# A change to a kernel

A Trainium2 kernel in raw Bass. Each change is traced through the code before it is run; then its result is given, and at the end why.

## The inputs

From the reference program:

~~~python
kernel_name = 'mk_macaron_d2_jaxref_r8_692c98'
~~~

The reference program's inputs, by name, type and shape:

~~~text
L0_attn_x: float32 [4, 1024, 128]
L0_attn_Wi: float32 [128, 128]
L0_attn_bi: float32 [128]
L0_attn_Wh: float32 [128, 128]
L0_attn_bh: float32 [128]
L0_ffn_w_up: float32 [512, 128]
L0_ffn_w_down: float32 [128, 512]
L1_attn_guidance_trajectories: float32 [64, 128]
L1_ffn_attn_mask: bool [512, 512]
L1_ffn_Wg: float32 [128, 16]
L1_ffn_Wq: float32 [16, 128, 64]
L1_ffn_bq: float32 [16, 64]
L1_ffn_Wkv: float32 [16, 128, 128]
L1_ffn_bkv: float32 [16, 128]
L1_ffn_Wo: float32 [16, 64, 128]
L1_ffn_bo: float32 [128]
L1_ffn_ln_g: float32 [128]
L1_ffn_ln_b: float32 [128]
~~~

## The kernel

This version passes the check below. Parts that the changes do not touch are left out, as marked.

~~~python
import math
from contextlib import ExitStack
import concourse.bass as bass
from concourse import mybir
fp32 = mybir.dt.float32
fp16 = mybir.dt.float16
bf16 = mybir.dt.bfloat16
ALU = mybir.AluOpType
ACT = mybir.ActivationFunctionType
P = 128
BATCH = 4
TIME = 1024
D = 128
FF = 512
BLOCKS = FF // P
STEPS = P // BATCH
TILES = TIME * BATCH // P
# ... lines 18 to 21 left out
MAG_EPS = 1e-6
# ... lines 23 to 25 left out
LO = 2048.0
def build(nc, x, wup_t, wdown_t, wi_t, wh_t, b_i, b_h, guides, ln_g, ln_b, ident32, ident16, diag_mask,
          window_mats, window_eps, out):
    ctx = ExitStack()
    with ctx:
        def sb(name, shape, dt=fp32):
            return ctx.enter_context(nc.sbuf_tensor(name, shape, dt))
# ... lines 33 to 38 left out
        down_w = sb("down_w", [P, BLOCKS * D], fp16)
        wh_parts = sb("wh_parts", [P, 3, P], bf16)
        wh_low = sb("wh_low", [P, P], fp16)
        wi_parts = sb("wi_parts", [P, 3, P], bf16)
# ... lines 43 to 46 left out
        id32 = sb("id32", [P, P])
        id16 = sb("id16", [P, P], fp16)
# ... lines 49 to 59 left out
        w32 = sb("w32", [P, 2, FF])
        wtmp = sb("wtmp", [P, 2, FF])
        absum = sb("absum", [P, 2])
        warm = sb("warm", [P, 1])
        thr = sb("thr", [P, 4])
        rw32 = sb("rw32", [P, 2, P])
        rtmp = sb("rtmp", [P, 2, P])
# ... lines 67 to 76 left out
        guess = [sb(f"guess{i}", [P, P], fp16) for i in range(2)]
        h_lo = [sb(f"h_lo{i}", [P, P], fp16) for i in range(2)]
        h_near = [sb(f"h_near{i}", [P, P], fp16) for i in range(2)]
        xi16 = sb("xi16", [P, P], fp16)
        F = {}
        for s in ("pre", "post"):
            F[s] = dict(
                bn=sb(s + "_bn", [P, 6]), mv=sb(s + "_mv", [P, 3]), sd=sb(s + "_sd", [P, 2]),
# ... lines 85 to 87 left out
                g_parts=sb(s + "_g_parts", [P, BLOCKS, 2, P], fp16), junk=sb(s + "_junk", [P, 2 * P]),
                ss=sb(s + "_ss", [P, 1]), rms=sb(s + "_rms", [P, 1]), rden=sb(s + "_rden", [P, 1]),
                rs=sb(s + "_rs", [P, 1]))
        ln_bn, ln_mv, ln_r = sb("ln_bn", [P, 6]), sb("ln_mv", [P, 3]), sb("ln_r", [P, 1])
        xn = sb("xn", [P, D])
        xn_hi, xn_lo = sb("xn_hi", [P, P], fp16), sb("xn_lo", [P, P], fp16)
        x1 = [sb(f"x1_{i}", [P, D]) for i in range(2)]
        x2 = [sb(f"x2_{i}", [P, D]) for i in range(2)]
# ... lines 96 to 98 left out
        N1 = dict(bn=sb("n1_bn", [P, 6]), mv=sb("n1_mv", [P, 3]), r=sb("n1_r", [P, 1]), t=sb("n1_t", [P, D]),
                  xb=sb("n1_xb", [P, D]))
        N2 = dict(bn=sb("n2_bn", [P, 6]), mv=sb("n2_mv", [P, 3]), r=sb("n2_r", [P, 1]), t=sb("n2_t", [P, D]),
                  xb=sb("n2_xb", [P, D]))
        e_bn, e_mv, e_r = sb("e_bn", [P, 6]), sb("e_mv", [P, 3]), sb("e_r", [P, 1])
# ... lines 104 to 109 stand in the diff
        unit = sb("unit", [P, D])
        u_hi, u_lo = sb("u_hi", [P, P], fp16), sb("u_lo", [P, P], fp16)
        th, omt, rec, ex = (sb(n, [P, P]) for n in ("th", "omt", "rec", "ex"))
        ex_hi, ex_lo = sb("ex_hi", [P, P], fp16), sb("ex_lo", [P, P], fp16)
# ... lines 114 to 117 left out
        Z = [bank("Z0"), bank("Z1")]
        HF = bank("HF")
        U = [bank("U0"), bank("U1")]
        ZP = bank("ZP")
        DN = bank("DN")
        TA = bank("TA")
        down_bank = {"pre": DN, "post": U[0]}
        T, A, T_pre = TA[:, 0:P], TA[:, 2 * P:2 * P + D + 1], DN[:, 0:P]
        S = {}
# ... lines 127 to 130 left out
        for n in ("lnbn", "lnmv", "lnve", "lnr", "xn", "xnT", "xnhi", "xnlo", "hT", "x2",
                  "n1bn", "n1mv", "n1ve", "n1r", "n1t", "n1xb", "x4", "ebn", "emv", "eve", "er", "emb",
                  "shift", "diff", "mag2", "mag", "magc", "irec", "imag", "mw", "c1", "unit", "unitT",
                  "uhi", "ulo", "dots", "th", "omt", "rec0", "rec1", "ex", "exhi", "exlo", "infl", "rsum", "c2",
                  "vn", "v", "vhi", "vlo", "win", "wden", "wrec", "wscale", "x5", "n2bn", "n2mv", "n2ve", "n2r",
# ... lines 136 to 142 stand in the diff
        near_ready, zp_ready, guess_ready = S["near"], S["zp"], S["guess"]
        block = ctx.enter_context(nc.Block())
        def after(eng, name, n):
            if isinstance(n, int) and n <= 0:
                return
            eng.wait_ge(S[name], n)
        def tile_of(t):
            return X[:, bass.ds(t * D, D)]
# ... lines 151 to 156 left out
        def after_recurrence():
# ... lines 158 to 160 left out
            for k in range(STEPS):
                placed.append((k, TILES, "last", k))
                placed.append((behind_first(k), TILES, "traj", k))
                placed.append((43 + k, TILES + 1, "last", k))
                placed.append((k + (31 if k <= 10 else 29), TILES + 1, "traj", k))
                placed.append((60 + k, TILES + 2, "last", k))
# ... lines 167 to 172 stand in the diff
            return min(r + 2, TILES) if isinstance(r, int) else r + 2
        @block.sync
        def _(sp):
            def moves(r, par, k, only=None):
# ... lines 177 to 183 stand in the diff
                        sp.dma_start(emb_before[0:BATCH, :], emb[par][0:BATCH, :]).then_inc(S["shift"], 16)
                if k == 12 and traj and r - 1 < TILES:
                    after(sp, "diff", n_b)
                    sp.dma_start(emb_before[0:BATCH, :], emb[par][P - BATCH:P, :]).then_inc(S["shift"], 16)
                if k == 10 and last:
                    after(sp, "x6", n_c)
                    sp.sem_inc(S["passed_sp"], 1)
                    sp.dma_start(out[bass.ds(row, P), :], X[:, bass.ds(col, D)]).then_inc(S["stored"], 16)
            sp.dma_start(X[:, 0:D], x[0:P, :]).then_inc(S["in_x0"], 16)
            sp.dma_start(w32[:, 0, :], wup_t).then_inc(S["in_up"], 16)
            sp.dma_start(id32[:], ident32).then_inc(S["in_id"], 16)
            sp.dma_start(w32[:, 1, :].rearrange("p (b d) -> p b d", b=BLOCKS),
                         wdown_t.rearrange("(b p) d -> p b d", p=P)).then_inc(S["in_down"], 16)
            sp.dma_start(rw32[:, 0, :], wi_t).then_inc(S["in_r"], 16)
            sp.dma_start(rw32[:, 1, :], wh_t).then_inc(S["in_r"], 16)
# ... lines 199 to 201 left out
            for c in range(4):
# ... lines 203 to 205 left out
                if c == 0:
                    sp.dma_start(id16[:], ident16).then_inc(S["in_i16"], 16)
# ... lines 208 to 223 left out
        def _(pool):
# ... lines 225 to 230 left out
            def bias_parts():
# ... lines 232 to 236 left out
                nc.gpsimd.tensor_tensor(brest[:], bsum[:], bpart[:, 0, :], ALU.subtract).then_inc(S["bsplit"], 1)
# ... lines 238 to 240 left out
                nc.gpsimd.tensor_tensor(bpart[:, 2, :], brest[:], bpart[:, 1, :], ALU.subtract).then_inc(S["bsplit"], 1)
                pool.wait_ge(S["in_id"], 16)
                pool.wait_ge(S["bsplit"], 5)
                for row in range(3):
                    nc.gpsimd.tensor_tensor(bpart[:, row, :], bpart[:, row, :],
                                            id32[:, row:row + 1].to_broadcast([P, P]),
                                            ALU.mult).then_inc(S["bsplit"], 1)
                pool.wait_ge(S["bsplit"], 7)
                nc.gpsimd.tensor_tensor(bias_rows[:], bpart[:, 0, :], bpart[:, 1, :], ALU.add).then_inc(S["bsplit"], 1)
                pool.wait_ge(S["bsplit"], 9)
                nc.gpsimd.tensor_tensor(bias_rows[:], bias_rows[:], bpart[:, 2, :], ALU.add).then_inc(S["biased"], 1)
            def g_low(s, n, half):
                f = F[s]
                after(pool, s + f"g{half}", n)
                b = slice(2 * half, 2 * half + 2)
                nc.gpsimd.tensor_tensor(
                    f["g_parts"][:, b, 1, :], f["g"][:, half * 256:half * 256 + 256].rearrange("p (b c) -> p b c", b=2),
                    f["g_parts"][:, b, 0, :], ALU.subtract).then_inc(S[s + f"glo{half}"], 1)
            def root(dst, src, exponent, need, made, n):
                after(pool, need, n)
                nc.gpsimd.tensor_tensor(dst, src, exponent, ALU.pow).then_inc(S[made], 1)
# ... lines 262 to 268 stand in the diff
                if k == 3 and first:
                    root(F["post"]["sd"][:], F["post"]["mv"][:, 1:3], p_half[:], "postve", "postsd", n_a)
                if k == 4 and traj:
                    root(e_r[:], e_mv[:, 2:3], p_mhalf[:], "eve", "er", n_b)
                if k == 5 and last:
                    after(pool, "x5", n_c)
# ... lines 275 to 304 stand in the diff
                    if r == 1:
                        after(pool, "lnready", 2)
                    after(pool, "posty", n_a)
                    nc.gpsimd.tensor_tensor(N1["xb"][:], x3[:], half_b[:], ALU.add).then_inc(S["n1xb"], 1)
# ... lines 309 to 314 left out
                iteration(r, r % 2)
            for r, stage, k in after_recurrence():
                fill(r, r % 2, k, stage)
        @block.scalar
# ... lines 319 to 334 stand in the diff
            def gelu_high(s, n, half):
                after(act, s + f"up{half}", n)
                nc.scalar.activation(F[s]["g_parts"][:, 2 * half:2 * half + 2, 0, :],
                                     U[half][:, 0:256].rearrange("p (b c) -> p b c", b=2), ACT.Gelu)
            def gelu_full(s, n, half):
                nc.scalar.activation(F[s]["g"][:, half * 256:half * 256 + 256], U[half][:, 0:256],
                                     ACT.Gelu).then_inc(S[s + f"g{half}"], 1)
# ... lines 342 to 347 stand in the diff
                    gelu_high("pre", n_pre, 0)
                if k == 8 and first:
                    high(F["post"]["a_hi"][:], T, "postxsT", "posta_hi", n_a)
                if k == 9 and pre:
                    gelu_full("pre", n_pre, 0)
                if k == 10 and pre:
                    gelu_high("pre", n_pre, 1)
                if k == 11 and pre:
# ... lines 356 to 362 stand in the diff
                    gelu_full("post", n_a, 0)
                if k == 15 and traj:
                    after(act, "mag", n_b)
                    nc.scalar.activation(mw[:], mag[:], ACT.Tanh, scale=2.0).then_inc(S["mw"], 1)
# ... lines 367 to 372 left out
                if k == 20 and traj:
                    after(act, "dots", n_b)
                    nc.scalar.activation(th[:], A[:, 0:P], ACT.Tanh).then_inc(S["th"], 1)
# ... lines 376 to 387 left out
            act.wait_ge(S["ones"], 1)
# ... lines 389 to 395 left out
        def _(dve):
            def step(r, par, k):
                cols = slice(BATCH * k, BATCH * k + BATCH)
# ... lines 399 to 401 left out
            def stats(dst, src, made):
                nc.vector.bn_stats(dst, src).then_inc(S[made], 1)
            def aggr(dst, src, need, made, n):
                after(dve, need, n)
                nc.vector.bn_aggr(dst, src).then_inc(S[made], 1)
            def add_eps(mv, need, made, n):
                after(dve, need, n)
                nc.vector.tensor_scalar(mv[:, 2:3], mv[:, 1:2], LN_EPS, None, ALU.add).then_inc(S[made], 1)
            def double_norm_eps(mv, need, made, n):
                after(dve, need, n)
                nc.vector.tensor_scalar(mv[:, 2:3], mv[:, 1:2], 1.0 + LN_EPS, LN_EPS * LN_EPS,
                                        ALU.mult, ALU.add).then_inc(S[made], 1)
            def normalise(dst, src, mv, scale, need, made, n):
                after(dve, need, n)
                nc.vector.tensor_scalar(dst, src, mv[:, 0:1], scale, ALU.subtract, ALU.mult).then_inc(S[made], 1)
            def gained(dst, src, mv, need, made, n):
                after(dve, need, n)
                nc.vector.scalar_tensor_tensor(dst, src, mv[:, 0:1], half_g[:], ALU.subtract,
                                               ALU.mult).then_inc(S[made], 1)
            def low(dst, src, hi, need, made, n):
                after(dve, need, n)
                nc.vector.tensor_tensor(dst, src, hi, ALU.subtract).then_inc(S[made], 1)
            def ffn_den(s, n):
                f = F[s]
                after(dve, s + "sd", n)
                nc.vector.scalar_tensor_tensor(f["den"][:], f["sd"][:, 1:2], RMS_EPS, f["sd"][:, 0:1],
                                               ALU.mult, ALU.add).then_inc(S[s + "den"], 1)
            def ffn_scale(s, n):
# ... lines 430 to 435 stand in the diff
                nc.vector.scalar_tensor_tensor(f["junk"][:], down_bank[s][:, P:3 * P], 1.0, dmask[:], ALU.mult, ALU.mult,
                                               accum_out=f["ss"][:]).then_inc(S[s + "ss"], 1)
            def out_den(s, n):
                f = F[s]
                after(dve, s + "rms", n)
                nc.vector.tensor_scalar(f["rden"][:], f["rms"][:], 2.0 / math.sqrt(FF), 2.0 * RMS_EPS,
                                        ALU.mult, ALU.add).then_inc(S[s + "rden"], 1)
            def out_scale(s, n):
                f = F[s]
                after(dve, s + "rden", n)
                nc.vector.reciprocal(f["rs"][:], f["rden"][:]).then_inc(S[s + "rs"], 1)
            def ffn_out(s, n, dst, res):
                f = F[s]
                after(dve, s + "rs", n)
                nc.vector.scalar_tensor_tensor(dst, down_bank[s][:, 0:P], f["rs"][:], res, ALU.mult,
                                               ALU.add).then_inc(S[s + "y"], 1)
            def fill(r, par, k, only=None):
                pre, first, traj, last = stages(r, only)
                n_pre, n_a, n_b, n_c = r + 2, r, r - 1, r - 2
                fp, fa = F["pre"], F["post"]
                pa, pb, pc = 1 - par, par, 1 - par
                prepared = r + 2 < TILES
                if r < 0:
                    if k == 0:
                        stats(fp["bn"][:], tile_of(0), "prebn")
                    if k == 1:
                        aggr(fp["mv"][:, 0:2], fp["bn"][:], "prebn", "premv", 1)
                        add_eps(fp["mv"], "premv", "preve", 1)
                    if k == 3:
                        ffn_den("pre", 1)
                        ffn_scale("pre", 1)
                    if k == 4:
# ... lines 468 to 483 stand in the diff
                    nc.vector.scalar_tensor_tensor(x4[pb][:], N1["t"][:], N1["r"][:], N1["xb"][:], ALU.mult,
# ... lines 485 to 493 stand in the diff
                    if traj:
                        after(dve, "x4", n_b)
                        stats(e_bn[:], x4[pb][:], "ebn")
                    if first:
                        add_eps(fa["mv"], "postmv", "postve", n_a)
                if k == 3:
# ... lines 500 to 506 left out
                    if last:
                        after(dve, "wden", n_c)
                        nc.vector.reciprocal(wrec[:], wden[:]).then_inc(S["wrec"], 1)
                    if traj:
                        add_eps(e_mv, "emv", "eve", n_b)
                    if last:
                        after(dve, "wrec", n_c)
                        nc.vector.tensor_tensor(wscale[:], wrec[:], gscale[:], ALU.mult).then_inc(S["wscale"], 1)
                if k == 4:
                    if pre and r >= 0:
                        low(fp["a_lo"][:], T_pre, fp["a_hi"][:], "prea_hi", "prea_lo", n_pre)
                    if last:
                        after(dve, "wscale", n_c)
                        nc.vector.scalar_tensor_tensor(x5[:], A[:, 0:D], wscale[:], x4[pc][:], ALU.mult,
                                                       ALU.add).then_inc(S["x5"], 1)
                if k == 5:
                    if first:
                        ffn_den("post", n_a)
                    if traj:
                        normalise(emb[pb][:], x4[pb][:], e_mv, e_r[:], "er", "emb", n_b)
                    if first:
# ... lines 528 to 534 stand in the diff
                if k == 7:
                    if last:
                        aggr(N2["mv"][:, 0:2], N2["bn"][:], "n2bn", "n2mv", n_c)
                    if prepared and r >= 0:
                        stats(fp["bn"][:], tile_of(r + 2), "prebn")
                    if last:
                        double_norm_eps(N2["mv"], "n2mv", "n2ve", n_c)
# ... lines 542 to 546 left out
                if k == 9:
                    if first:
                        low(fa["a_lo"][:], T, fa["a_hi"][:], "posta_hi", "posta_lo", n_a)
                    if last:
                        after(dve, "n2t", n_c)
                        after(dve, "n2r", n_c)
                        nc.vector.scalar_tensor_tensor(tile_of(r - 3), N2["t"][:], N2["r"][:], N2["xb"][:], ALU.mult,
# ... lines 554 to 585 stand in the diff
                    low(u_lo[:], unit_bank(r), u_hi[:], "uhi", "ulo", n_b)
                if k == 19 and pre:
                    out_den("pre", n_pre)
                    out_scale("pre", n_pre)
                if k == 20:
                    if pre:
                        ffn_out("pre", n_pre, x1[1 - par][:], tile_of(r + 1))
                    if traj:
                        after(dve, "th", n_b)
                        nc.vector.tensor_scalar(omt[:], th[:], -1.0, 1.0, ALU.mult, ALU.add).then_inc(S["omt"], 1)
                if k == 21 and pre:
# ... lines 597 to 604 stand in the diff
                    after(dve, "vn" if half else "omt", n_b)
                    nc.vector.reciprocal(rec[:, c], omt[:, c]).then_inc(S[f"rec{half}"], 1)
                if k == 23 and pre:
                    normalise(xn[:], x1[1 - par][:], ln_mv, ln_r[:], "lnr", "xn", n_pre)
                if k == 25 and first:
                    sum_squares("post", n_a)
                if k == 26:
                    if pre:
                        low(xn_lo[:], T, xn_hi[:], "xnhi", "xnlo", n_pre)
                    if traj:
                        after(dve, "rec1", n_b)
                        nc.vector.scalar_tensor_tensor(ex[:], th[:], 1.0, rec[:], ALU.add,
                                                       ALU.mult).then_inc(S["ex"], 1)
# ... lines 618 to 623 left out
                if k == 28:
                    if first:
                        ffn_out("post", n_a, x3[:], x2[pa][:])
                    if pre:
                        after(dve, "xi", n_pre)
                        nc.vector.tensor_scalar(xi16[:], Z[1 - par][:, 0:P], HALF_MAX, -HALF_MAX, ALU.min,
                                                ALU.max).then_inc(S["xi16"], 1)
# ... lines 631 to 649 left out
                        double_norm_eps(N1["mv"], "n1mv", "n1ve", n_a)
                if k == 31:
# ... lines 652 to 655 left out
                    if traj:
                        after(dve, "vhi", n_b)
                        nc.vector.scalar_tensor_tensor(v_lo[pb][:], v_hi[pb][:], -LO, v[:], ALU.mult,
                                                       ALU.add).then_inc(S["vlo"], 1)
# ... lines 660 to 668 left out
            def sum_weights(loaded, i):
                dve.wait_ge(S[loaded], 16)
                nc.vector.tensor_reduce(absum[:, i:i + 1], w32[:, i, :], mybir.AxisListType.X, ALU.add,
                                        apply_absolute_value=True).then_inc(S["abs"], 1)
            def ternary_weights(w, i):
                dve.wait_ge(S["thr_sum"], i + 1)
                for sign in (0, 1):
                    nc.vector.tensor_scalar(thr[:, 2 * sign + i:2 * sign + i + 1], (A, HF)[i][:, 0:1],
                                            (0.5 - sign) / (FF * D), None, ALU.mult).then_inc(S["thr"], 1)
                dve.wait_ge(S["thr"], 2 * i + 2)
                nc.vector.tensor_scalar(wtmp[:, i, :], w32[:, i, :], thr[:, 2 + i:3 + i], None,
                                        ALU.is_lt).then_inc(S["below"], 1)
# ... lines 681 to 687 stand in the diff
                nc.vector.tensor_scalar(wh_low[:], rw32[:, 1, :], HALF_MAX, -HALF_MAX, ALU.min,
# ... lines 689 to 704 stand in the diff
                if k == 3:
# ... lines 706 to 717 stand in the diff
                if k == 0:
                    dve.wait_ge(S["in_x"], 48)
                    dve.wait_ge(S["in_c"], 32)
                if k == 10:
                    dve.wait_ge(S["in_g"], 16)
                    dve.wait_ge(S["pads"], 2)
                    nc.vector.tensor_tensor(gwork[:], g32[:], g32[:], ALU.mult).then_inc(S["gprep"], 1)
                if k == 11:
                    dve.wait_ge(S["gprep"], 1)
                    nc.vector.reduce_sum(gsm[:, 0:1], gwork[:], mybir.AxisListType.X).then_inc(S["gprep"], 1)
                if k == 12:
                    nc.vector.reduce_max(gsm[:, 1:2], gwork[:], mybir.AxisListType.X).then_inc(S["gprep"], 1)
                if k == 13:
                    dve.wait_ge(S["in_ln"], 32)
                    nc.vector.tensor_scalar(half_g[:], half_g[:], 0.5, None, ALU.mult).then_inc(S["lnready"], 1)
                    nc.vector.tensor_scalar(half_b[:], half_b[:], 0.5, None, ALU.mult).then_inc(S["lnready"], 1)
                if k == 14:
                    dve.wait_ge(S["gpe"], 1)
                    nc.vector.reduce_max(gone[0:1, 0:1], A[0:1, 0:GUIDES], mybir.AxisListType.X).then_inc(S["gprep"], 1)
                if k == 15:
                    dve.wait_ge(S["gprep"], 4)
                    nc.vector.tensor_scalar(gone[0:1, 1:2], gone[0:1, 0:1], 1.0, None, ALU.max).then_inc(S["gprep"], 1)
                if k == 18:
                    dve.wait_ge(S["gpe"], 2)
                    nc.vector.tensor_copy(gmax2[:], A[:, 64:65]).then_inc(S["gprep"], 1)
                if k == 22:
                    dve.wait_ge(S["gps"], 2)
                    nc.vector.reciprocal(igscale[:], gscale[:]).then_inc(S["gprep"], 1)
                    nc.vector.tensor_scalar(gsm[:, 3:4], gsm[:, 2:3], RMS_EPS, None, ALU.max).then_inc(S["gprep"], 1)
# ... lines 747 to 753 left out
                    nc.vector.tensor_scalar(gwork[:], g32[:], gsm[:, 4:5], None, ALU.mult).then_inc(S["gprep"], 1)
                    nc.vector.tensor_copy(guide_val[0:GUIDES, 0, 0:D], gval[:]).then_inc(S["gprep"], 1)
# ... lines 756 to 763 left out
                    nc.vector.tensor_copy(guide_hat[:, 0, 0:GUIDES], A[:, 0:GUIDES]).then_inc(S["gprep"], 1)
# ... lines 765 to 775 left out
        def _(pe):
            def mm(dst, stationary, moving, start, stop):
                return nc.tensor.matmul(dst, stationary, moving, start=start, stop=stop, skip_group_check=True)
# ... lines 779 to 793 left out
            def ahead_step(r, par, k):
                cols = slice(BATCH * k, BATCH * k + BATCH)
                side, last = before(par, k)
# ... lines 797 to 801 left out
            def low_step(r, par, k):
                cols = slice(BATCH * k, BATCH * k + BATCH)
                side, last = before(par, k)
# ... lines 805 to 807 left out
                pe.wait_ge(hlo_ready, r * STEPS + k)
                loaded(Z[par][:, cols], wh_low[:], h_lo[side][:, last], False, True).then_inc(z_ready, 1)
            def up(s, n, i):
                b, part = i // 2, i % 2
# ... lines 812 to 816 left out
                last = mm(U[b // 2][:, (b % 2) * P:(b % 2) * P + P], up_w[:, b * P:b * P + P], a[:], part == 0,
                          part == 1)
                if i in (3, 7):
                    last.then_inc(S[s + f"up{i // 4}"], 1)
            def down(s, n, i):
                b, part = i // 2, i % 2
                if i in (0, 4):
                    after(pe, s + f"glo{i // 4}", n)
                mm(down_bank[s][:, 0:P], F[s]["g_parts"][:, b, part, :], down_w[:, b * D:b * D + D], i == 0, i == 7)
            def gram(s, b):
                g = F[s]["g_parts"]
                last = mm(down_bank[s][:, P:3 * P], g[:, b, 0, :], g[:, b, :, :].rearrange("p a c -> p (a c)"),
# ... lines 829 to 834 stand in the diff
            def biases(par):
                mm(Z[1 - par][:, 0:P], bias_rows[:], ones16[:], True, False)
            def first_biases(i):
                mm(Z[i][:, 0:P], bias[:], ones32[0:1, :], True, False)
            def input_product(n, par, i):
# ... lines 840 to 843 left out
                last = mm(Z[1 - par][:, 0:P], w, a, False, False)
                if i == 4:
                    last.then_inc(S["xi"], 1)
            def fill(r, par, k, only=None):
                pre, first, traj, last = stages(r, only)
# ... lines 849 to 856 stand in the diff
                    whole = r == 3
                    mm(A, wmats[:, 4 if whole else 0, :], v_hi[pc][:], True, False)
                    done = mm(A, wmats[:, 5 if whole else 1, :], v_lo[pc][:], False, whole)
# ... lines 860 to 863 left out
                if k == 2 and pre:
                    if r == -1:
                        pe.wait_ge(S["in_id"], 16)
                    if r == 1:
                        pe.wait_ge(S["gprep"], 17)
# ... lines 869 to 874 left out
                if k in (5, 6) and pre:
                    if r == -1 and k == 5:
                        pe.wait_ge(S["tern"], 1)
                    for i in range(4):
                        up("pre", r + 2, 4 * (k - 5) + i)
                if k == 7 and first:
                    transpose(F["post"]["xs"][:], "postxs", r, "postxsT", T)
                if k == 10 and first:
                    if r == TILES:
# ... lines 884 to 904 stand in the diff
                    after(pe, "ulo", r - 1)
# ... lines 906 to 919 stand in the diff
                    if r == 0:
# ... lines 921 to 926 stand in the diff
                    input_product(r + 2, par, 4)
                if k == 28 and traj:
                    after(pe, "exlo", r - 1)
# ... lines 930 to 941 stand in the diff
                if r == 0 and k == 16:
                    pe.wait_ge(S["gprep"], 5)
                    mm(A[:, 64:65], ones32[0:1, :], gone[0:1, 1:2], True, True).then_inc(S["gpe"], 1)
                if r == 0 and k == 27:
                    pe.wait_ge(S["gprep"], 11)
                    pe.wait_ge(S["xnlo"], 2)
                    nc.tensor.transpose(A[:, 0:GUIDES], gwork[:], id32[0:GUIDES, 0:GUIDES]).then_inc(S["gpe"], 1)
            def turn(r, par, k):
                opening = r == 0 and k == 0
                if opening:
                    pe.wait_ge(S["in_i16"], 16)
                    input_copy(r, k).then_inc(zp_ready, 1)
# ... lines 954 to 967 left out
def window_constants():
# ... lines 969 to 971 left out
    for to in range(STEPS):
# ... lines 973 to 980 left out
        unit = 10 * max(w - 1, 1)
# ... lines 982 to 1022 left out
~~~

## The check

Each version is built for the chip and then run in the instruction-level simulator with its race detector on. The run must end, and the outputs must be finite and agree with the reference within bounds. A version can fail by a data race, a semaphore race, a deadlock, NaN or inf, wrong values, a read of memory that it has not written, or a refusal by the build. The simulator fills memory that was never written with NaN and refuses most reads of bytes that still belong to an earlier tile.

## Change 1, to the kernel above

~~~diff
--- before.py
+++ after.py
@@ -104,6 +104,7 @@
         emb = [sb(f"emb{i}", [P, D]) for i in range(2)]
         emb_before = sb("emb_before", [P, D])
         diff = sb("diff", [P, D])
+        minus_four, minus_before = sb("minus_four", [P, P]), sb("minus_before", [P, P])
         sq_junk = sb("sq_junk", [P, D])
         mag2, mag, magc, irec, imag = (sb(n, [P, 1]) for n in ("mag2", "mag", "magc", "irec", "imag"))
         mw, c1, c2, rsum = (sb(n, [P, 1]) for n in ("mw", "c1", "c2", "rsum"))
@@ -136,7 +137,7 @@
                   "n2t", "n2xb", "x6",
                   "z", "h", "near", "zp", "guess", "hlo", "xi", "xi16", "stored",
                   "in_x0", "in_x1", "in_x", "in_up", "in_down", "in_id", "in_mask", "in_r", "in_b1", "in_b", "in_g", "in_i16", "in_c", "in_ln",
-                  "split", "abs", "thr_sum", "thr", "tern", "below", "gprep", "gps", "gpe", "ones",
+                  "split", "abs", "abs_down", "vgate", "steps", "shifts", "ghi", "glo", "wcol", "thr_sum", "thr", "tern", "below", "gprep", "gps", "gpe", "ones",
                   "pconst", "bsplit", "biased", "ones16", "lnready", "pads", "passed_sp"):
             S[n] = sem(n)
         z_ready, h_ready, hlo_ready = S["z"], S["h"], S["hlo"]
@@ -167,6 +168,10 @@
             rank = {(TILES, "first"): 0, (TILES, "last"): 1, (TILES, "traj"): 2, (TILES + 1, "last"): 3,
                     (TILES + 1, "traj"): 4, (TILES + 2, "last"): 5}
             return [(r, stage, k) for _, r, stage, k in sorted(placed, key=lambda e: (e[0], rank[e[1], e[2]]))]
+        def mixed(r):
+            return DN[:, 0:P] if r == TILES else x2[1 - r % 2][:]
+        def step_of(r):
+            return U[1][:, 0:P] if r == TILES + 1 else diff[:]
         def unit_bank(r):
             return DN[:, 0:P] if r == TILES + 1 else T
         def pre_count(r):
@@ -177,7 +182,7 @@
                 _, _, traj, last = stages(r, only)
                 n_b, n_c = r - 1, r - 2
                 row, col = (r - 3) * P, (r - 3) * D
-                if k == 6 and traj:
+                if k == 6 and traj and r <= TILES:
                     after(sp, "emb", n_b)
                     sp.dma_start(emb_before[BATCH:P, :], emb[par][0:P - BATCH, :]).then_inc(S["shift"], 16)
                     if r == 2:
@@ -262,7 +267,7 @@
             def fill(r, par, k, only=None):
                 pre, first, traj, last = stages(r, only)
                 n_pre, n_a, n_b, n_c = r + 2, r, r - 1, r - 2
-                if k == (23 if r < 0 else 10) and r + 2 < TILES:
+                if k == (19 if r < 0 else 10) and r + 2 < TILES:
                     root(F["pre"]["sd"][:], F["pre"]["mv"][:, 1:3], p_half[:], "preve", "presd", r + 3)
                 if k == 1 and r < 0:
                     root(F["pre"]["sd"][:], F["pre"]["mv"][:, 1:3], p_half[:], "preve", "presd", n_pre)
@@ -275,30 +280,38 @@
                     nc.gpsimd.tensor_tensor(N2["xb"][:], x5[:], half_b[:], ALU.add).then_inc(S["n2xb"], 1)
                 if k == 7 and last:
                     root(N2["r"][:], N2["mv"][:, 2:3], p_mhalf[:], "n2ve", "n2r", n_c)
-                if k == 9 and pre:
+                if k == 9 and pre and r >= 0:
                     g_low("pre", n_pre, 0)
-                if k == 11 and pre:
+                if k == 11 and pre and r >= 0:
                     g_low("pre", n_pre, 1)
                 if k == 13 and traj:
                     root(mag[:], mag2[:], p_half[:, 0:1], "mag2", "mag", n_b)
-                if k == 14 and first:
+                if k == 14 and first and r < TILES:
                     g_low("post", n_a, 0)
                 if k == 16 and r == 0:
                     root(gsm[:, 2:3], gsm[:, 0:1], p_half[0:GUIDES, 0:1], "gprep", "gps", 2)
                 if k == 16 and traj:
-                    after(pool, "unit", n_b)
+                    after(pool, "c1", n_b)
                     nc.gpsimd.tensor_tensor(vn[:], unit[:], c1[:].to_broadcast([P, D]), ALU.mult).then_inc(S["vn"], 1)
                 if k == 17:
                     if pre:
                         root(F["pre"]["rms"][:], F["pre"]["ss"][:], p_half[:, 0:1], "press", "prerms", n_pre)
                 if k == 18 and r == 0:
                     root(gscale[:], gmax2[:], p_half[:, 0:1], "gprep", "gps", 6)
-                if k == 18 and first:
+                if k == 18 and first and r < TILES:
                     g_low("post", n_a, 1)
                 if k == 22 and pre:
                     root(ln_r[:], ln_mv[:, 2:3], p_mhalf[:], "lnve", "lnr", n_pre)
                 if k == 22 and r == 0:
                     bias_parts()
+                if k == 20 and r == 2:
+                    nc.gpsimd.tensor_scalar(minus_before[:, 0:BATCH], id32[:, P - BATCH:P], -1.0, None,
+                                            ALU.mult).then_inc(S["steps"], 1)
+                    nc.gpsimd.memset(minus_before[:, BATCH:P], 0.0).then_inc(S["steps"], 1)
+                    nc.gpsimd.tensor_scalar(minus_four[:, 0:BATCH], id32[:, 0:BATCH], 1.0, None,
+                                            ALU.mult).then_inc(S["steps"], 1)
+                    nc.gpsimd.tensor_tensor(minus_four[:, BATCH:P], id32[:, BATCH:P], id32[:, 0:P - BATCH],
+                                            ALU.subtract).then_inc(S["shifts"], 1)
                 if k == 25 and first:
                     root(F["post"]["rms"][:], F["post"]["ss"][:], p_half[:, 0:1], "postss", "postrms", n_a)
                 if k == 29 and first:
@@ -319,16 +332,19 @@
         def _(act):
             def step(r, par, k):
                 cols = slice(BATCH * k, BATCH * k + BATCH)
-                if r == 0 and k == 0:
-                    act.wait_ge(S["xi"], 1)
-                else:
+                if not (r == 0 and k == 0):
                     act.wait_ge(z_ready, r * STEPS + k)
                 nc.scalar.activation(HF[:, cols], Z[par][:, cols], ACT.Tanh).then_inc(h_ready, 1)
                 nc.scalar.activation(h_near[par][:, cols], Z[par][:, cols], ACT.Tanh).then_inc(near_ready, 1)
             def foresee(r, par, k):
                 cols = slice(BATCH * k, BATCH * k + BATCH)
-                act.wait_ge(zp_ready, r * STEPS + (k + 1))
-                nc.scalar.activation(guess[par][:, cols], ZP[:, cols], ACT.Tanh).then_inc(guess_ready, 1)
+                first = r == 0 and k == 0
+                if first:
+                    act.wait_ge(S["xi16"], 1)
+                else:
+                    act.wait_ge(zp_ready, r * STEPS + (k + 1))
+                nc.scalar.activation(guess[par][:, cols], (Z[par] if first else ZP)[:, cols],
+                                     ACT.Tanh).then_inc(guess_ready, 1)
             def high(dst, src, need, made, n, scale=1.0):
                 after(act, need, n)
                 nc.scalar.activation(dst, src, ACT.Copy, scale=scale).then_inc(S[made], 1)
@@ -342,6 +358,10 @@
             def fill(r, par, k, only=None):
                 pre, first, traj, last = stages(r, only)
                 n_pre, n_a, n_b, n_c = r + 2, r, r - 1, r - 2
+                if k == 2 and r == -1:
+                    act.wait_ge(S["in_down"], 16)
+                    nc.scalar.activation(wtmp[:, 1, :], w32[:, 1, :], ACT.Abs,
+                                         accum_out=absum[:, 1:2]).then_inc(S["abs_down"], 1)
                 if k == 3 and pre:
                     high(F["pre"]["a_hi"][:], T_pre, "prexsT", "prea_hi", n_pre)
                 if k == 7 and pre:
@@ -356,7 +376,7 @@
                     gelu_full("pre", n_pre, 1)
                 if k == 12 and traj:
                     after(act, "diff", n_b)
-                    nc.scalar.activation(sq_junk[:], diff[:], ACT.Square, accum_out=mag2[:]).then_inc(S["mag2"], 1)
+                    nc.scalar.activation(sq_junk[:], step_of(r), ACT.Square, accum_out=mag2[:]).then_inc(S["mag2"], 1)
                 if k == 13 and first:
                     gelu_high("post", n_a, 0)
                 if k == 14 and first:
@@ -430,6 +450,13 @@
                 f = F[s]
                 after(dve, s + "den", n)
                 nc.vector.reciprocal(f["scale"][:], f["den"][:]).then_inc(S[s + "scale"], 1)
+            def g_low(s, n, half):
+                f = F[s]
+                after(dve, s + f"g{half}", n)
+                b = slice(2 * half, 2 * half + 2)
+                nc.vector.tensor_tensor(
+                    f["g_parts"][:, b, 1, :], f["g"][:, half * 256:half * 256 + 256].rearrange("p (b c) -> p b c", b=2),
+                    f["g_parts"][:, b, 0, :], ALU.subtract).then_inc(S[s + f"glo{half}"], 1)
             def sum_squares(s, n):
                 f = F[s]
                 after(dve, s + "gram", n)
@@ -468,16 +495,24 @@
                         normalise(fp["xs"][:], tile_of(0), fp["mv"], fp["scale"][:], "prescale", "prexs", 1)
                     if k == 6:
                         low(fp["a_lo"][:], T_pre, fp["a_hi"][:], "prea_hi", "prea_lo", 1)
+                    if k == 9:
+                        g_low("pre", 1, 0)
+                    if k == 10:
+                        split_high()
+                        g_low("pre", 1, 1)
+                        split_rest(0)
                     if k == 18:
                         dve.wait_ge(S["in_x1"], 16)
-                if k == 18 and r < 0:
-                    stats(fp["bn"][:], tile_of(r + 2), "prebn")
-                    aggr(fp["mv"][:, 0:2], fp["bn"][:], "prebn", "premv", r + 3)
-                    add_eps(fp["mv"], "premv", "preve", r + 3)
-                if k == 29 and r < 0:
-                    ffn_den("pre", r + 3)
-                    ffn_scale("pre", r + 3)
-                    normalise(fp["xs"][:], tile_of(r + 2), fp["mv"], fp["scale"][:], "prescale", "prexs", r + 3)
+                        stats(fp["bn"][:], tile_of(1), "prebn")
+                        split_rest(1)
+                        aggr(fp["mv"][:, 0:2], fp["bn"][:], "prebn", "premv", 2)
+                        split_rest(2)
+                        add_eps(fp["mv"], "premv", "preve", 2)
+                if k == 22 and r < 0:
+                    add_eps(ln_mv, "lnmv", "lnve", 1)
+                    ffn_den("pre", 2)
+                    ffn_scale("pre", 2)
+                    normalise(fp["xs"][:], tile_of(1), fp["mv"], fp["scale"][:], "prescale", "prexs", 2)
                 if k == 0 and traj:
                     after(dve, "n1t", n_b)
                     after(dve, "n1r", n_b)
@@ -485,9 +520,10 @@
                                                    ALU.add).then_inc(S["x4"], 1)
                 if k == 1 and first:
                     after(dve, "hT", n_a)
-                    nc.vector.tensor_tensor(x2[pa][:], DN[:, 0:P], x1[pa][:], ALU.add).then_inc(S["x2"], 1)
-                    after(dve, "x2", n_a)
-                    stats(fa["bn"][:], x2[pa][:], "postbn")
+                    if r < TILES:
+                        nc.vector.tensor_tensor(x2[pa][:], DN[:, 0:P], x1[pa][:], ALU.add).then_inc(S["x2"], 1)
+                        after(dve, "x2", n_a)
+                    stats(fa["bn"][:], mixed(r), "postbn")
                 if k == 2:
                     if first:
                         aggr(fa["mv"][:, 0:2], fa["bn"][:], "postbn", "postmv", n_a)
@@ -528,7 +564,7 @@
                         ffn_scale("post", n_a)
                 if k == 6:
                     if first:
-                        normalise(fa["xs"][:], x2[pa][:], fa["mv"], fa["scale"][:], "postscale", "postxs", n_a)
+                        normalise(fa["xs"][:], mixed(r), fa["mv"], fa["scale"][:], "postscale", "postxs", n_a)
                     if last:
                         after(dve, "x5", n_c)
                         stats(N2["bn"][:], x5[:], "n2bn")
@@ -554,32 +590,32 @@
                                                        ALU.add).then_inc(S["x6"], 1)
                 if k == 10 and prepared and r >= 0:
                     add_eps(fp["mv"], "premv", "preve", r + 3)
-                if k == 11 and traj:
+                if k == 11 and traj and r <= TILES:
                     after(dve, "shift", 32 * n_b)
                     nc.vector.tensor_tensor(diff[:], emb[pb][:], emb_before[:], ALU.subtract).then_inc(S["diff"], 1)
-                if k == 13 and prepared and r >= 0:
+                if k == 12 and prepared and r >= 0:
                     ffn_den("pre", r + 3)
                     ffn_scale("pre", r + 3)
-                if k == 14:
-                    if traj:
-                        after(dve, "mag", n_b)
-                        nc.vector.tensor_scalar(magc[:], mag[:], MAG_EPS, None, ALU.max).then_inc(S["magc"], 1)
-                    if prepared and r >= 0:
-                        normalise(fp["xs"][:], tile_of(r + 2), fp["mv"], fp["scale"][:], "prescale", "prexs", r + 3)
-                    if traj:
-                        after(dve, "magc", n_b)
-                        nc.vector.reciprocal(irec[:], magc[:]).then_inc(S["irec"], 1)
+                if k == 13 and prepared and r >= 0:
+                    normalise(fp["xs"][:], tile_of(r + 2), fp["mv"], fp["scale"][:], "prescale", "prexs", r + 3)
+                if k in (14, 18) and first and r == TILES:
+                    g_low("post", n_a, k // 18)
+                if k == 14 and traj:
+                    after(dve, "mag", n_b)
+                    nc.vector.tensor_scalar(magc[:], mag[:], MAG_EPS, None, ALU.max).then_inc(S["magc"], 1)
+                    after(dve, "magc", n_b)
+                    nc.vector.reciprocal(irec[:], magc[:]).then_inc(S["irec"], 1)
+                    after(dve, "irec", n_b)
+                    nc.vector.tensor_scalar(imag[:], mag[:], MAG_EPS, irec[:], ALU.is_gt,
+                                            ALU.mult).then_inc(S["imag"], 1)
                 if k == 15 and traj:
-                    after(dve, "irec", n_b)
-                    nc.vector.scalar_tensor_tensor(imag[:], mag[:], MAG_EPS, irec[:], ALU.is_gt,
-                                                   ALU.mult).then_inc(S["imag"], 1)
+                    after(dve, "imag", n_b)
+                    nc.vector.tensor_scalar(unit[:], step_of(r), imag[:], None, ALU.mult).then_inc(S["unit"], 1)
+                if k == 16 and traj:
                     after(dve, "mw", n_b)
                     nc.vector.tensor_scalar(c1[:], mw[:], igscale[:], (1.0 - GUIDE) * LO, ALU.mult,
                                             ALU.mult).then_inc(S["c1"], 1)
-                    after(dve, "imag", n_b)
-                    nc.vector.tensor_scalar(unit[:], diff[:], imag[:], None, ALU.mult).then_inc(S["unit"], 1)
-                if k == 16 and traj:
-                    nc.vector.tensor_scalar(v[:, D:D + 1], mw[:], LO, None, ALU.mult)
+                    nc.vector.tensor_scalar(v[:, D:D + 1], mw[:], LO, None, ALU.mult).then_inc(S["vgate"], 1)
                 if k == 17 and pre:
                     sum_squares("pre", n_pre)
                 if k == 18 and traj:
@@ -597,8 +633,10 @@
                     after(dve, "prey", n_pre)
                     stats(ln_bn[:], x1[1 - par][:], "lnbn")
                     aggr(ln_mv[:, 0:2], ln_bn[:], "lnbn", "lnmv", n_pre)
-                if k == 22 and pre:
+                if k == 22 and pre and r >= 0:
                     add_eps(ln_mv, "lnmv", "lnve", n_pre)
+                if k == 13 and first and r == TILES:
+                    nc.vector.tensor_copy(x2[pa][:], DN[:, 0:P]).then_inc(S["x2"], 1)
                 if k in (22, 24) and traj:
                     half = (k - 22) // 2
                     c = slice(half * P // 2, (half + 1) * P // 2)
@@ -681,7 +719,7 @@
                 dve.wait_ge(S["below"], i + 1)
                 nc.vector.scalar_tensor_tensor(w[:], w32[:, i, :], thr[:, i:i + 1], wtmp[:, i, :], ALU.is_gt,
                                                ALU.subtract).then_inc(S["tern"], 1)
-            def recurrent_weights():
+            def split_high():
                 dve.wait_ge(S["in_b1"], 32)
                 nc.vector.tensor_tensor(bias[:], rbias1[0:1, 0, :], rbias1[0:1, 1, :], ALU.add).then_inc(S["tern"], 1)
                 dve.wait_ge(S["in_r"], 32)
@@ -689,16 +727,17 @@
                                         ALU.max).then_inc(S["tern"], 1)
                 for i, w in enumerate((wi_parts, wh_parts)):
                     nc.vector.tensor_copy(w[:, 0, :], rw32[:, i, :]).then_inc(S["split"], 1)
+            def split_rest(part):
                 for i, w in enumerate((wi_parts, wh_parts)):
-                    dve.wait_ge(S["split"], 1 + i)
-                    nc.vector.tensor_tensor(rtmp[:, i, :], rw32[:, i, :], w[:, 0, :],
-                                            ALU.subtract).then_inc(S["split"], 1)
-                for i, w in enumerate((wi_parts, wh_parts)):
-                    dve.wait_ge(S["split"], 3 + i)
-                    nc.vector.tensor_copy(w[:, 1, :], rtmp[:, i, :]).then_inc(S["split"], 1)
-                for i, w in enumerate((wi_parts, wh_parts)):
-                    dve.wait_ge(S["split"], 5 + i)
-                    nc.vector.tensor_tensor(w[:, 2, :], rtmp[:, i, :], w[:, 1, :], ALU.subtract).then_inc(S["tern"], 1)
+                    dve.wait_ge(S["split"], 2 * part + 1 + i)
+                    if part == 0:
+                        nc.vector.tensor_tensor(rtmp[:, i, :], rw32[:, i, :], w[:, 0, :],
+                                                ALU.subtract).then_inc(S["split"], 1)
+                    if part == 1:
+                        nc.vector.tensor_copy(w[:, 1, :], rtmp[:, i, :]).then_inc(S["split"], 1)
+                    if part == 2:
+                        nc.vector.tensor_tensor(w[:, 2, :], rtmp[:, i, :], w[:, 1, :],
+                                                ALU.subtract).then_inc(S["tern"], 1)
             def first_tile(k):
                 if k == 0:
                     dve.wait_ge(S["in_x0"], 16)
@@ -706,12 +745,8 @@
                     sum_weights("in_up", 0)
                 if k == 5:
                     ternary_weights(up_w, 0)
-                if k == 7:
-                    sum_weights("in_down", 1)
                 if k == 8:
                     ternary_weights(down_w, 1)
-                if k == 9:
-                    recurrent_weights()
                 if k == 16:
                     dve.wait_ge(S["in_mask"], 16)
             def prepare_guides(k):
@@ -829,6 +864,19 @@
                           b == 0, b == BLOCKS - 1)
                 if b == BLOCKS - 1:
                     last.then_inc(S[s + "gram"], 1)
+            def down_and_gram(s, n):
+                g, d = F[s]["g_parts"], down_bank[s]
+                for b in range(BLOCKS):
+                    if b in (0, 2):
+                        after(pe, s + f"g{b // 2}", n)
+                    mm(d[:, 0:P], g[:, b, 0, :], down_w[:, b * D:b * D + D], b == 0, False)
+                    mm(d[:, P:2 * P], g[:, b, 0, :], g[:, b, 0, :], False, False)
+                for b in range(BLOCKS):
+                    if b in (0, 2):
+                        after(pe, s + f"glo{b // 2}", n)
+                    mm(d[:, 0:P], g[:, b, 1, :], down_w[:, b * D:b * D + D], False, False)
+                    last = mm(d[:, 2 * P:3 * P], g[:, b, 0, :], g[:, b, 1, :], False, b == BLOCKS - 1)
+                last.then_inc(S[s + "gram"], 1)
             def transpose(src, need, n, made, dst):
                 after(pe, need, n)
                 nc.tensor.transpose(dst, src, id32[:]).then_inc(S[made], 1)
@@ -849,8 +897,10 @@
                 pa, pb, pc = 1 - par, par, 1 - par
                 if k == 0 and first:
                     if r == TILES:
+                        after(pe, "prey", r)
+                        mm(DN[:, 0:P], id32[:], x1[pa][:], True, False)
                         after(pe, "hlo", r * STEPS)
-                    mm(DN[:, 0:P], guess[pa][:], id16[:], True, False)
+                    mm(DN[:, 0:P], guess[pa][:], id16[:], r < TILES, False)
                     mm(DN[:, 0:P], h_lo[pa][:], id16[:], False, True).then_inc(S["hT"], 1)
                 if k == 1 and last:
                     after(pe, "vlo", r - 2)
@@ -884,21 +934,32 @@
                         after(pe, "preg0", r)
                     for i in range(4):
                         up("post", r, i)
-                if k == 11 and pre:
+                if r == -1 and k == 11:
+                    pe.wait_ge(S["tern"], 2)
+                    down_and_gram("pre", 1)
+                if k == 11 and pre and r >= 0:
                     for i in range(4):
                         down("pre", r + 2, i)
                 if k == 12 and first:
                     for i in range(4, 8):
                         up("post", r, i)
-                if k == 13 and pre:
+                if k == 13 and pre and r >= 0:
                     for i in range(4, 8):
                         down("pre", r + 2, i)
-                if k in (14, 15) and pre:
+                if k in (14, 15) and pre and r >= 0:
                     gram("pre", 2 * k - 28)
                     gram("pre", 2 * k - 27)
+                if k == 7 and r == TILES + 1 and traj:
+                    after(pe, "shifts", 1)
+                    mm(U[1][:, 0:P], minus_before[:], emb[1 - par][:], True, False)
+                if k == 8 and r == TILES + 1 and traj:
+                    after(pe, "emb", r - 1)
+                    mm(U[1][:, 0:P], minus_four[:], emb[par][:], False, True).then_inc(S["diff"], 1)
                 if k == 16 and traj:
                     transpose(unit[:], "unit", r - 1, "unitT", unit_bank(r))
-                if k == 17 and first:
+                if k == 17 and first and r == TILES:
+                    down_and_gram("post", r)
+                if k == 17 and first and r < TILES:
                     for i in range(4):
                         down("post", r, i)
                 if k == 19 and traj:
@@ -906,14 +967,14 @@
                     mm(A[:, 0:P], guide_hat[:, 0, :], u_hi[:], True, False)
                     mm(A[:, 0:P], guide_hat[:, 1, :], u_hi[:], False, False)
                     mm(A[:, 0:P], guide_hat[:, 0, :], u_lo[:], False, True).then_inc(S["dots"], 1)
-                if k == 20 and first:
+                if k == 20 and first and r < TILES:
                     for i in range(4, 8):
                         down("post", r, i)
-                if k in (21, 22) and first:
+                if k in (21, 22) and first and r < TILES:
                     gram("post", 2 * k - 42)
                     gram("post", 2 * k - 41)
                 if r == -1 and k == 19:
-                    pe.wait_ge(S["tern"], 6)
+                    pe.wait_ge(S["tern"], 3)
                     first_biases(0)
                     first_biases(1)
                 if k == 24 and pre:
@@ -921,6 +982,8 @@
                         pe.wait_ge(S["gprep"], 6)
                     transpose(xn[:], "xn", r + 2, "xnT", T)
                 if k == 26 and pre:
+                    if r == -1:
+                        pe.wait_ge(S["tern"], 6)
                     for i in range(4):
                         input_product(r + 2, par, i)
                 if k == 27 and pre:
@@ -930,12 +993,10 @@
                     mm(A, ex_hi[:], guide_val[:, 0, :], True, False)
                     mm(A, ex_hi[:], guide_val[:, 1, :], False, False)
                     mm(A, ex_lo[:], guide_val[:, 0, :], False, True).then_inc(S["infl"], 1)
-                if r == -1 and k in (1, 7):
-                    i = k // 7
-                    pe.wait_ge(S["abs"], i + 1)
+                if r == -1 and k in (1, 3):
+                    i = k // 3
+                    pe.wait_ge(S["abs_down" if i else "abs"], 1)
                     mm((A, HF)[i][:, 0:1], ones32[:], absum[:, i:i + 1], True, True).then_inc(S["thr_sum"], 1)
-                if r == -1 and k == 9:
-                    pe.wait_ge(S["tern"], 2)
                 if r == 0 and k == 13:
                     pe.wait_ge(S["gprep"], 3)
                     nc.tensor.transpose(A[0:1, 0:GUIDES], gsm[:, 1:2], id32[0:GUIDES, 0:GUIDES]).then_inc(S["gpe"], 1)
~~~

### Trace

1. Inventory, in diff order:
   - `minus_four` and `minus_before` added, 512 B per partition each.
   - Seven semaphore names added.
   - `mixed`/`step_of` point the last rounds at `DN[:, 0:P]` and `U[1][:, 0:P]`.
   - SP's k=6 shift stops after r=TILES (32).
   - Pool: the `presd` root moves from 23 to 19 for r<0, `g_low` is restricted, `vn` waits on `c1`, and constants are built at r=2, k=20.
   - ACT: the first `foresee` reads `Z[par]` after `xi16`; `step` drops its `xi` wait; an Abs fills `absum[:, 1:2]`; Square reads `step_of(r)`.
   - DVE: its own `g_low`, `split_high`/`split_rest`, tile-1 preparation, `mixed(r)`, `diff` cut at TILES, `imag`/`unit`/`c1` reordered, late `x2` copy.
   - PE: `down_and_gram`, x1 added into DN, shift matmuls in U[1], `tern` and `abs_down` waits.

2. Space grows by 1 KiB per partition. Seven semaphores join the list; `ghi`, `glo`, `wcol` are only created. The full count rests partly on omitted lines.

3. Shift constants. Matmul gives lhsT.T @ rhs. `minus_before[:, 0:BATCH]` is -id32 columns 124..127, so output rows 0..3 get -previous[124..127]; columns 4..127 are zeroed. `minus_four` gives emb[i] for i<4 and emb[i]-emb[i-4] beyond. The sum is the old `diff`. All 128 columns of both are written. Does PE's `after(pe, "shifts", 1)` cover the three earlier Pool writes? The Trainium skill's GPSIMD page says each core starts instruction N+1 after its own share of N, and completion needs all eight cores, so the fourth completing implies the other three. `id32` was awaited by Pool in `bias_parts` (r=0).

4. U[1] at r=33. Its last users are `up("post", 32, ..)` and the ACT gelus. PE passed `after(pe, s + f"glo{b // 2}", n)` at place 17, behind `postg1`, hence behind ACT's reads; the shift matmuls sit at places 38 and 39. The first uses start=True, the second accumulates. ACT's Square follows `diff`; DVE's `unit` follows mag2, mag, imag. No two engines meet in that bank.

5. `diff` semaphore: DVE makes 1..31, PE makes the 32nd. PE's increment waits `emb` ≥ 32, which DVE raises at place 36. DVE's 31st is at `behind_first(11)`, whose body is left out; if that is anywhere before place 36, the increments are ordered by DVE's FIFO. `emb[1 - par]` read at k=7 has no wait of its own; PE earlier passed the unit transpose for n=31, after that emb, again if `behind_first(16)` is below 38. Nothing printed suggests otherwise. SP's k=12 copy at r=32 has no consumer now and clashes with nothing.

6. DN at r=32: `after(pe, "prey", r)` gives x1 of tile 32, stored at r=30 in `x1[1 - 0]`; `pa`=1 agrees. The start moves to this matmul (`r < TILES` is false for guess). DN = x1 + guess.T + h_lo.T, the old x2. The `hlo` wait now follows the DN write: is an older DN reader open? The last are `ffn_out` (covered by `prey`) and DVE's x2 read in round 31 at k=1, long before, on whose normalised result PE's later post work depended. DVE reads DN at k=1, 6 and 13; the next DN writer is the unit transpose at r=33 (place 45), behind `unit` from DVE.

7. The late copy writes `x2[pa]` at k=13, and `ffn_out` reads it at k=28 after `postrs`, a later DVE increment. The VectorE page warns of consecutive operations; here `sum_squares`, Pool's root and several waited DVE operations stand between, and its queue is strict FIFO.

8. `down_and_gram`. Bits: b=0 start=True on columns 0:P clears the bank; P:2P is written with clear bits, so it overwrites, then accumulates; 2P:3P likewise in the second loop. No later start clears a partial sum. Columns match `dmask` and `down_bank[s][:, P:3 * P]`. In post, the overwrite of U[0] waits `postg0`, after ACT read it; the U[1] half is untouched. `last` carries `gram`, and PE completes in order, so the down product is covered.

9. Could its longer wait lock? PE at place 17 needs DVE's `g_low` at place 18. `k // 18` gives halves 0 and 1. DVE's first traj operation needing PE's k=16 transpose is `low(u_lo...)` at k=18, and rank puts "first" before "traj" at equal places. No cycle for a non-advancing `behind_first`. At r=-1, DVE k=10 waits ACT k=11, which needs only PE k=6; no cycle.

10. `preglo` is raised by DVE once, then by Pool. Pool's second follows `preg0` ≥ 2, behind PE's later up products, behind PE's wait for the first. For post, DVE's last increment is ordered similarly. No wait can be met by the wrong one.

11. `tern`: up 1, down 2, bias 3, wh_low 4, split parts 5 and 6. PE waits 1, 2, 3, 6 match `up`, `down_and_gram`, `first_biases`, `input_product`. `split`: high gives 1, 2; part 0 waits 1, 2 and gives 3, 4; part 1 waits 3, 4 and gives 5, 6; part 2 waits 5, 6.

12. Abs: ACT writes `wtmp[:, 1, :]`, DVE rewrites it after `thr_sum` ≥ 2, behind PE's `abs_down`. DVE's dropped `in_down` wait is inherited by that chain. ACT's k=2 wait precedes PE k=3; no cycle.

13. First recurrence step: `xi16` ≥ 1 is made at r=-1 (par 1) from `Z[0]`, and round 0 reads `Z[0]`. DVE awaited `xi`, so the product is complete and DVE's read is over. `step` without a wait needs `foresee` ahead of it on ACT; that loop is left out. The `zp` count is unchanged, as the opening `input_copy` still increments.

14. Tile 1 preparation: `preve` 2 at DVE k=18, Pool k=19, DVE k=22 `ffn_den`; `lnve` precedes those waits, so Pool k=22 is fed. For r≥0, `ffn_den` at 12 follows Pool k=10. `imag` as tensor_scalar keeps (mag > eps)*irec. `vn` after `c1` covers `unit`, earlier on DVE.

15. Nothing printed fails. The riskiest access is PE's write to U[1] at r=33, closed by the `glo1` wait in `down_and_gram`; remaining doubt lies in `behind_first` and the ACT step order. The forecast is a pass.

Verdict before the run: it passes the check (chance of passing: 80 in 100).

### Result

The version failed with a semaphore race.

~~~text
SemaphoreRace: The program ends on core 0 but no engine of the core is ordered after these semaphore increments. Wait for each on core 0 before the program ends (a plain Pool drain also waits for Pool's own DMAs):
  semaphore $166 shift: SP (I-287) (incremented it to 1008)
~~~

## Trying a fix

The message says that SP's increment of `shift` to 1008 is followed by no ordered engine at the program's end. DVE waits `32 * n_b`. Rounds 2 to 32 each need two increments of 16, so the last wait, at r = 32 with n_b = 31, is for 992. The k = 12 copy prepares the next round, and its guard `r - 1 < TILES` still lets it run at r = 32, giving 1008. The change set this off with `if k == 11 and traj and r <= TILES:`, which removed the wait at r = 33. Step 5 saw the copy lose its consumer but judged it harmless. A repair must drop the copy, since nothing reads its rows; an added wait would only keep a useless DMA. The k = 6 copies already stop at TILES.

~~~diff
--- before.py
+++ after.py
@@ -188,5 +188,5 @@
                     if r == 2:
                         sp.dma_start(emb_before[0:BATCH, :], emb[par][0:BATCH, :]).then_inc(S["shift"], 16)
-                if k == 12 and traj and r - 1 < TILES:
+                if k == 12 and traj and r < TILES:
                     after(sp, "diff", n_b)
                     sp.dma_start(emb_before[0:BATCH, :], emb[par][P - BATCH:P, :]).then_inc(S["shift"], 16)
~~~

The copy at r = 31 still feeds the subtraction of round 32, and `shift` now ends at 992, exactly DVE's last wait. The dropped copy also takes SP's wait on `diff` with it, but no printed access depends on that wait. No count or space grows. The message names only this increment, so a second fault is possible only in checks that come later, such as the values. Chance of passing: 88 in 100.

The patched version passed the check.

The pass confirms that without round 32's k = 12 copy the program ends with no increment left unordered, and that the outputs stay within bounds; the patched version was not run on a chip. It cures the fault by removing a copy nobody used, adds no wait and keeps the change. It gives up only that copy and SP's `diff` wait before it. The sentence above that a repair must drop the copy is too strong: a DVE wait for 1008 is another possible mend, untested.

## Why change 1 failed

The rule comes from the message: by the program's end some engine of the core must be ordered after each DMA's increment. This run shows that it holds even where nobody reads the data. Before the change, round 33 supplied that order: its k=6 DMA brought `shift` to 1024, and DVE's `after(dve, "shift", 32 * n_b)` with n_b=32 covered the k=12 copy too. The run does not show whether the unawaited DMA would do harm on a chip.

The trace in hindsight. Step 5 went wrong: "SP's k=12 copy at r=32 has no consumer now and clashes with nothing." It found the orphaned DMA, but tested only its bytes. It assumed that a copy without a reader is harmless and never asked who waits for its `then_inc(S["shift"], 16)`.

Step 1 had noted that the k=6 shift stops after r=32 and that `diff` is cut at TILES. Counting `shift` on from there to the end of the program, increments against waits, would have shown the excess. The check also lists a semaphore race as a failure.

Step 15's "Nothing printed fails" is false for the same reason: the copy's guard and the cut wait are both printed. It placed the remaining doubt in `behind_first` and the ACT step order, and so left this place out of its ranking.

To carry over. When a change removes a wait on a semaphore, recount that semaphore to the end of the program: a remaining DMA, such as an earlier round's prefetch, may still increment it past the last wait. If no engine is ordered after that increment, this checker rejects the program even when nobody reads the data.
